# A change to a kernel

A Trainium2 kernel in raw Bass. Each change is traced through the code before it is run; then its result is given, and at the end why.

## The inputs

The reference program's inputs, by name, type and shape:

~~~text
x: float32 [16, 512, 384]
adj: float32 [16, 512, 512]
L0_gnn_Wq: float32 [384, 384]
L0_gnn_bq: float32 [384]
L0_gnn_Wk: float32 [384, 384]
L0_gnn_bk: float32 [384]
L0_gnn_Wv: float32 [384, 384]
L0_gnn_bv: float32 [384]
L0_gnn_beta: float32 []
L1_gnn_Wl: float32 [2, 384, 384]
L1_gnn_bl: float32 [2, 384]
L1_gnn_Ws: float32 [2, 384, 384]
L1_gnn_bs: float32 [2, 384]
L1_gnn_Wr: float32 [2, 384, 384]
L1_gnn_br: float32 [2, 384]
L1_gnn_ln_w: float32 [2, 384]
L1_gnn_ln_b: float32 [2, 384]
~~~

## The kernel

This version passes the check below. Parts that the changes do not touch are left out, as marked.

~~~python
import concourse.bass as bass
from concourse import mybir
from contextlib import ExitStack
F32 = mybir.dt.float32
F32R = mybir.dt.float32r
ALU = mybir.AluOpType
ACT = mybir.ActivationFunctionType
P = 128
MASKED = 9.0e15
LN_EPS = 1e-5
GCN_LN_EPS = 1e-12
GCN_SUM_EPS = 1e-10
def cols(t, size=P):
    return slice(t * size, (t + 1) * size)
TERMS = [(1, 0), (0, 1), (0, 0)]
def attention_phase(nc, x, adj, wq, bq, wk, bk, wv, bv, beta, x1_out):
    NB, N, D = x.shape
    H, HD = 12, 32
    R, C = N // P, D // P
    HG = P // HD
    G = H // HG
    UN = G * R * HG
    QSCALE = -1.0 / float(HD) ** 0.5
# ... lines 24 to 26 left out
    with ExitStack() as ctx:
        def sb(name, shape, dt=F32):
            return ctx.enter_context(nc.sbuf_tensor(name, shape, dt))
        def pb(name, shape):
            return ctx.enter_context(nc.psum_tensor(name, shape, F32))
        def sem(name):
            return ctx.enter_context(nc.semaphore(name))
# ... lines 34 to 40 left out
        ident = sb("a_ident", [P, P])
# ... lines 42 to 49 left out
        h_part = [h_hi, h_lo]
        qk_src = sb("a_qk_src", [P, 2, 4, N], F32R)
        stack = sb("a_stack", [P, H, 2, N], F32R)
        STACKED = [(0, 2), (0, 3), (1, 2), (1, 3)]
        v_sb = sb("a_v", [P, 2, R, D])
        adj_raw = sb("a_adj_raw", [P, R, N])
        neg_adj = sb("a_neg_adj", [P, 2, R, N])
        probs = sb("a_probs", [P, 4, N])
        neg_max = sb("a_neg_max", [P, UN])
        row_sum = sb("a_row_sum", [P, 2, R, H])
# ... lines 60 to 63 left out
        ps_scores = [pb(f"a_ps_scores{i}", [P, N]) for i in range(2)]
# ... lines 65 to 69 left out
        settled_sp, settled_pool, settled_dve = sem("a_settled_sp"), sem("a_settled_pool"), sem("a_settled_dve")
        setup = sem("a_setup")
        x_in, adj_in = sem("a_x_in"), sem("a_adj_in")
        neg_steps, neg_ready = sem("a_neg_steps"), sem("a_neg_ready")
# ... lines 74 to 79 left out
        v_mm, v_ready = sem("a_v_mm"), sem("a_v_ready")
        scores_mm, shifted, exp_done = sem("a_scores_mm"), sem("a_shifted"), sem("a_exp_done")
        pt_mm, pt_by_act, pt_by_dve = sem("a_pt_mm"), sem("a_pt_by_act"), sem("a_pt_by_dve")
        pv_mm, ctx_t_ready = sem("a_pv_mm"), sem("a_ctx_t_ready")
        inv_ready, out_mm, out_scaled = sem("a_inv_ready"), sem("a_out_mm"), sem("a_out_scaled")
        x1_added, x1_stored = sem("a_x1_added"), sem("a_x1_stored")
        def by_dve(u):
            return u % 3 == 2
        def act_moved(u):
            return 2 * (u // 3) + min(u % 3 + 1, 2)
        def dve_moved(u):
            return (u + 1) // 3
        ACT_MOVES, DVE_MOVES = act_moved(UN - 1), dve_moved(UN - 1)
        def unit(u):
            return u // (R * HG), u // HG % R, (u // (R * HG)) * HG + u % HG
        DMAS_PER_GROUP = HG * len(STACKED)
        QK_STEPS = {1: 0, 2: 10}
        OUT_STEP = 6
        STATS_STEP, Z_STEP, HT_STEP = 18, 22, 25
        QK0_STEP = 28
        V_STEP = 34
        T_LAG, PV_LAG = 3, 7
        V_BANK = OUT_BANK = [2, 0, 1, 2]
        def walk(eng, body):
            body(0, 0, False, True, True)
            with eng.Fori(0, (NB - 2) // 2) as i:
                body(i * 2 + 1, 1, True, True, True)
                body(i * 2 + 2, 0, True, True, True)
            body(NB - 1, 1, True, True, False)
            body(NB, 0, True, False, False)
        block = ctx.enter_context(nc.Block())
        @block.sync
        def _(sp):
# ... lines 113 to 123 left out
            def stack_group(b, par, t):
                sp.wait_ge(qk_hi, b * 2 * G + 2 * t + 2)
                sp.sem_inc(settled_sp, 1)
                sp.wait_ge(qk_lo, b * 2 * G + 2 * t + 2)
                sp.sem_inc(settled_sp, 1)
                ring = (par + t) % 2
                for j in range(HG):
                    for s, (q, k) in enumerate(STACKED):
                        sp.dma_start(
                            stack[cols(s, HD), t * HG + j, :, :].bitcast(F32),
                            qk_src[cols(j, HD), ring, q:k + 1:k - q, :].bitcast(F32),
                        ).then_inc(stack_in[t], 16)
            def body(b, par, prev, cur, nxt):
                c = b + 1
                if cur:
                    if prev:
                        sp.wait_ge(scores_mm, b * UN - UN + 2 * R * HG)
                        sp.sem_inc(settled_sp, 1)
                    stack_group(b, par, 1)
                if prev:
                    for r in range(R):
                        sp.wait_ge(x1_added, b * R - R + r + 1)
                        sp.sem_inc(settled_sp, 1)
                        sp.dma_start(x1_v[b - 1][:, r], x1_sb[:, r]).then_inc(x1_stored, 16)
                if nxt:
                    sp.sem_inc(settled_sp, 1)
                    sp.dma_start(x_sb[:, 1 - par], x_v[c]).then_inc(x_in, 16)
                    if prev:
                        sp.wait_ge(x1_stored, b * R * 16)
                        sp.sem_inc(settled_sp, 1)
                    sp.wait_ge(neg_ready, b + 1)
                    sp.sem_inc(settled_sp, 1)
                    sp.dma_start(adj_raw[:, :, :], adj_v[c]).then_inc(adj_in, 16)
                if cur:
                    if prev:
                        sp.wait_ge(scores_mm, b * UN)
                        sp.sem_inc(settled_sp, 1)
                    stack_group(b, par, 2)
                if nxt:
                    sp.wait_ge(scores_mm, b * UN + R * HG)
                    sp.sem_inc(settled_sp, 1)
                    stack_group(c, 1 - par, 0)
# ... lines 166 to 200 left out
            def body(b, par, prev, cur, nxt):
                if prev:
                    for r in range(R):
                        pool.wait_ge(out_scaled, b * R - R + r + 1)
                        pool.tensor_tensor(x1_sb[:, r], x1_sb[:, r], x_sb[:, 1 - par, r], ALU.add
                                           ).then_inc(x1_added, 1)
                if nxt:
                    prepare(b + 1, 1 - par, False)
# ... lines 209 to 212 left out
            def transpose_h(c, ch):
                for r in range(R):
                    last = nc.tensor.transpose(ps_mm[ch][:, cols(r)], z[:, r, cols(ch)], ident[:, :])
                last.then_inc(ht_mm, 1)
            def project_qk(t, m, ch):
                for n, (a, h) in enumerate(TERMS):
                    last = nc.tensor.matmul(ps_mm[m][:, :], w_part[a][:, m, ch, cols(t)], h_part[h][:, ch, :],
                                            start=(ch == 0 and n == 0), stop=(ch == C - 1 and n == 2))
                if ch == C - 1:
                    last.then_inc(qk_mm, 1)
            def project_v(r, ch):
                for n, (h, a) in enumerate(TERMS):
                    last = nc.tensor.matmul(ps_mm[V_BANK[r]][:, 0:D], h_part[h][:, ch, cols(r)],
                                            w_part[a][:, 2, ch, :],
                                            start=(ch == 0 and n == 0), stop=(ch == C - 1 and n == 2))
                if ch == C - 1:
                    last.then_inc(v_mm, 1)
            def v_bank_free(c, r):
                if r == 0:
                    pe.wait_ge(h_lo_ready, c * C + C)
                elif r == 3:
                    pe.wait_ge(v_ready, c * R + 1)
                else:
                    pe.wait_ge(qk_lo, c * 2 * G + r)
# ... lines 237 to 338 left out
        def _(act):
            def relu_h(c, ch):
                act.wait_ge(ht_mm, c * C + ch + 1)
                act.activation(h_hi[:, ch, :], ps_mm[ch][:, :], ACT.Relu).then_inc(h_hi_ready, 1)
            def move_qk(b, par, t, m, prev):
                act.wait_ge(qk_mm, b * 2 * G + 2 * t + m + 1)
                if m == 0:
                    if t == 2:
                        act.wait_ge(stack_in[0], b * 16 * DMAS_PER_GROUP + 16 * DMAS_PER_GROUP)
                    elif prev:
                        act.wait_ge(stack_in[t + 1], b * 16 * DMAS_PER_GROUP)
                act.activation(qk_src[:, (par + t) % 2, 2 * m, :], ps_mm[m][:, :], ACT.Identity,
                               bias=bias_qk[:, m, t:t + 1]).then_inc(qk_hi, 1)
            def body(b, par, prev, cur, nxt):
                for n in range(UN if cur else PV_LAG):
                    for t, at in QK_STEPS.items():
                        if cur and n in (at + 3, at + 6):
                            move_qk(b, par, t, (n - at) // 3 - 1, prev)
                    if nxt:
                        if HT_STEP < n <= HT_STEP + C:
                            relu_h(b + 1, n - HT_STEP - 1)
                        if n in (QK0_STEP + 3, QK0_STEP + 6):
                            move_qk(b + 1, 1 - par, 0, (n - QK0_STEP) // 3 - 1, True)
                    if cur:
                        t, r, h = unit(n)
                        act.wait_ge(shifted, b * UN + n + 1)
                        act.activation(probs[:, n % 4, :], probs[:, n % 4, :], ACT.Exp, scale=-1.0,
                                       bias=neg_max[:, n:n + 1], accum_out=row_sum[:, par, r, h:h + 1]
                                       ).then_inc(exp_done, 1)
                    u = n - T_LAG
                    if not by_dve(u) and ((u >= 0 and cur) or (u < 0 and prev)):
                        act.wait_ge(pt_mm, b * UN + u + 1)
                        if u // HG >= 2 or prev:
                            act.wait_ge(pv_mm, b * G * R + u // HG - 1)
                        act.activation(probs_t[:, u % 8, :, :], ps_probs_t[u % 2][:, :].rearrange(
                            "p (k q) -> p k q", k=R), ACT.Copy).then_inc(pt_by_act, 1)
                    g = (n - 1 - PV_LAG) // HG
                    if (n - 1 - PV_LAG) % HG == 0 and g % R == R - 1 and ((g >= 0 and cur) or (g == -1 and prev)):
                        t = g % (G * R) // R
                        act.wait_ge(pv_mm, b * G * R + g + 1)
                        if g >= 0:
                            act.wait_ge(out_mm, b * R)
                        act.activation(ctx_t[:, t, :], ps_ctx[:, :], ACT.Copy).then_inc(ctx_t_ready, 1)
            for ch in range(C):
                relu_h(0, ch)
# ... lines 384 to 388 left out
        def _(dve):
# ... lines 390 to 392 left out
            def stats(c, par, r):
                if r == 0:
                    dve.wait_ge(x_in, c * 16 + 16)
                    dve.wait_ge(aggr_done, c * R)
                nc.vector.bn_stats(bn[:, r, :], x_sb[:, par, r]).then_inc(stats_done, 1)
            def aggregate(c, r):
                dve.wait_ge(stats_done, c * R + r + 1)
                if r == 0:
                    dve.wait_ge(z_ready, c * R)
                dve.sem_inc(settled_dve, 1)
                nc.vector.bn_aggr(mean_var[:, r, :], bn[:, r, :]).then_inc(aggr_done, 1)
            def normalise(c, par, r):
                dve.wait_ge(rstd_ready, c + 1)
                dve.wait_ge(ht_mm, c * C)
                nc.vector.tensor_scalar(z[:, r], x_sb[:, par, r], mean_var[:, r, 0:1], rstd[:, r:r + 1],
                                        ALU.subtract, ALU.mult).then_inc(z_ready, 1)
            def split_h(c, ch):
                dve.wait_ge(h_hi_ready, c * C + ch + 1)
                nc.vector.scalar_tensor_tensor(out=h_lo[:, ch, :], in0=ps_mm[ch][:, :], scalar=0.0,
                                               in1=h_hi[:, ch, :].bitcast(F32), op0=ALU.max, op1=ALU.subtract
                                               ).then_inc(h_lo_ready, 1)
            def split_qk(b, par, t, m):
                dve.wait_ge(qk_hi, b * 2 * G + 2 * t + m + 1)
                ring = (par + t) % 2
                nc.vector.scalar_tensor_tensor(out=qk_src[:, ring, 2 * m + 1, :], in0=ps_mm[m][:, :],
                                               scalar=bias_qk[:, m, t:t + 1],
                                               in1=qk_src[:, ring, 2 * m, :].bitcast(F32),
                                               op0=ALU.add, op1=ALU.subtract).then_inc(qk_lo, 1)
            def move_v(c, par, r, prev):
                dve.wait_ge(v_mm, c * R + r + 1)
                if prev:
                    dve.wait_ge(pv_mm, c * G * R - G * R)
                nc.vector.tensor_tensor(v_sb[:, par, r], ps_mm[V_BANK[r]][:, 0:D], bias_v[:, :], ALU.add
                                        ).then_inc(v_ready, 1)
            def body(b, par, prev, cur, nxt):
                c = b + 1
                for n in range(UN if cur else OUT_STEP + R + 1):
                    if cur:
                        t, r, h = unit(n)
                        if n == 0:
                            dve.wait_ge(neg_ready, b + 1)
                        dve.wait_ge(scores_mm, b * UN + n + 1)
                        if prev or n >= 4:
                            dve.wait_ge(pt_mm, b * UN + n - 3)
                        dve.sem_inc(settled_dve, 1)
                        nc.vector.tensor_tensor_reduce(
                            out=probs[:, n % 4, :], in0=ps_scores[n % 2][:, :], in1=neg_adj[:, par, r],
                            scale=1.0, scalar=3.0e38, op0=ALU.add, op1=ALU.min,
                            accum_out=neg_max[:, n:n + 1]).then_inc(shifted, 1)
                    for t, at in QK_STEPS.items():
                        if cur and n in (at + 4, at + 7):
                            split_qk(b, par, t, (n - at - 1) // 3 - 1)
                    if prev and n == OUT_STEP - 1:
                        dve.wait_ge(exp_done, b * UN)
                        nc.vector.reciprocal(inv_sum[:, :, :], row_sum[:, 1 - par]).then_inc(inv_ready, 1)
                    if prev and OUT_STEP < n <= OUT_STEP + R:
                        r = n - OUT_STEP - 1
                        dve.wait_ge(out_mm, b * R - R + r + 1)
                        if r == 0:
                            dve.wait_ge(inv_ready, b)
                            if not cur:
                                dve.wait_ge(x1_stored, b * R * 16 - R * 16)
                        nc.vector.tensor_tensor(
                            x1_sb[:, r].rearrange("p (h d) -> p h d", d=HD),
                            ps_mm[OUT_BANK[r]][:, 0:D].rearrange("p (h d) -> p h d", d=HD),
                            inv_sum[:, r, :].unsqueeze(2).to_broadcast([P, H, HD]), ALU.mult
                        ).then_inc(out_scaled, 1)
                    if nxt:
                        for r in range(R):
                            if n == STATS_STEP + r // 2:
                                stats(c, 1 - par, r)
                        for r in range(R):
                            if n == STATS_STEP + 1 + r // 2:
                                aggregate(c, r)
                            if n == Z_STEP + r // 2:
                                normalise(c, 1 - par, r)
                        if HT_STEP + 1 < n <= HT_STEP + 1 + C:
                            split_h(c, n - HT_STEP - 2)
                        if n in (QK0_STEP + 4, QK0_STEP + 7):
                            split_qk(c, 1 - par, 0, (n - QK0_STEP - 1) // 3 - 1)
                        if n >= V_STEP + 3 and (n - V_STEP) % 3 == 0 and n <= V_STEP + 3 * R:
                            move_v(c, 1 - par, (n - V_STEP) // 3 - 1, prev)
                    u = n - T_LAG
                    if by_dve(u) and ((u >= 0 and cur) or (-T_LAG <= u < 0 and prev)):
                        dve.wait_ge(pt_mm, b * UN + u + 1)
                        if u // HG >= 2 or prev:
                            dve.wait_ge(pv_mm, b * G * R + u // HG - 1)
                        nc.vector.tensor_copy(probs_t[:, u % 8, :, :], ps_probs_t[u % 2][:, :].rearrange(
                            "p (k q) -> p k q", k=R)).then_inc(pt_by_dve, 1)
# ... lines 482 to 486 left out
            dve.wait_ge(consts_in, 64)
            nc.vector.tensor_scalar(w_raw[:, 0], w_raw[:, 0], QSCALE, None, ALU.mult).then_inc(setup, 1)
            nc.vector.tensor_scalar(bias_qk[:, 0, :], bias_qk[:, 0, :], QSCALE, None, ALU.mult).then_inc(setup, 1)
            nc.vector.tensor_scalar(neg_beta[:, :], neg_beta[:, :], -1.0, None, ALU.mult).then_inc(setup, 1)
            for r in range(R):
                normalise(0, 0, r)
# ... lines 493 to 505 left out
def convolution_phase(nc, x1_in, adj, wl, bl, ws, bs, wr, br, gain, shift, out):
    NB, N, D = x1_in.shape
    L = wl.shape[0]
    R, C = N // P, D // P
    STEPS = 2 * L
    U_SCALE = 1.0 / float(D) ** 0.5
    x1_v = x1_in.rearrange("b (r p) d -> b p r d", p=P)
    out_v = out.rearrange("b (r p) d -> b p r d", p=P)
    adj_v = adj.rearrange("b (r p) n -> b p r n", p=P)
    with ExitStack() as ctx:
        def sb(name, shape, dt=F32):
            return ctx.enter_context(nc.sbuf_tensor(name, shape, dt))
        def pb(name, shape):
            return ctx.enter_context(nc.psum_tensor(name, shape, F32))
        def sem(name):
            return ctx.enter_context(nc.semaphore(name))
        LEFT, RIGHT, SELF = 0, 1, 2
# ... lines 523 to 525 left out
        bias = sb("b_bias", [P, L, 3, D])
# ... lines 527 to 530 left out
        ident = sb("b_ident", [P, P])
# ... lines 532 to 537 left out
        h_part = [h_hi, h_lo]
        h_full = sb("b_h_full", [P, 2, N])
        bn_x = sb("b_bn_x", [P, R, 6])
        mv_x = sb("b_mv_x", [P, R, 2])
        var_x = sb("b_var_x", [P, R])
        rstd_x = sb("b_rstd_x", [P, R])
        adj_sb = sb("b_adj", [P, 2, R, N])
        delta = sb("b_delta", [P, R, N])
        neg_max = sb("b_neg_max", [P, R])
        exp_sum = sb("b_exp_sum", [P, R])
        delta_sum = sb("b_delta_sum", [P, R])
        diag = sb("b_diag", [P, R])
        diag_out = sb("b_diag_out", [P, P])
        denom = sb("b_denom", [P, 3, R])
        full = sb("b_full", [P, 4, D])
# ... lines 553 to 562 left out
        ps_u = [pb(f"b_ps_u{i}", [P, N]) for i in range(2)]
# ... lines 564 to 567 left out
        settled_sp, settled_pool, settled_dve = sem("b_settled_sp"), sem("b_settled_pool"), sem("b_settled_dve")
# ... lines 569 to 571 left out
        adj_loaded = [sem(f"b_adj_loaded{q}") for q in range(2)]
        stats_x, aggr_x = sem("b_stats_x"), sem("b_aggr_x")
        eps_x, rstd_x_ready = sem("b_eps_x"), sem("b_rstd_x_ready")
        z_ready, ht_mm = sem("b_z_ready"), sem("b_ht_mm")
        h_hi_ready, h_full_ready, h_lo_ready = sem("b_h_hi_ready"), sem("b_h_full_ready"), sem("b_h_lo_ready")
        u_mm, u_neg, exp_done = sem("b_u_mm"), sem("b_u_neg"), sem("b_exp_done")
        delta_ready, diag_ready = sem("b_delta_ready"), sem("b_diag_ready")
        denom_steps, denom_ready = sem("b_denom_steps"), sem("b_denom_ready")
        rows_mm, full_ready = sem("b_rows_mm"), sem("b_full_ready")
        rows_hi, rows_lo = sem("b_rows_hi"), sem("b_rows_lo")
        at_mm, at_hi, at_lo, at_diag_ready = sem("b_at_mm"), sem("b_at_hi"), sem("b_at_lo"), sem("b_at_diag_ready")
        mixed_mm, mixed_ready = sem("b_mixed_mm"), sem("b_mixed_ready")
        stats_m, aggr_m = sem("b_stats_m"), sem("b_aggr_m")
# ... lines 585 to 587 left out
        PRODUCTS = [(r, m) for r in range(R) for m in (LEFT, RIGHT, SELF)]
        SPLIT = [(r, m) for r in range(R) for m in (LEFT, RIGHT)]
        AT_AFTER = {4: 0, 6: 1, 8: 2, 10: 3}
        FEATURES_AFTER = {0: (0, 1), 1: (2,)}
        def walk(eng, pair):
            pair(0, False, True)
            with eng.Fori(1, NB // 2 - 1) as i:
                pair(i, True, True)
            pair(NB // 2 - 1, True, False)
# ... lines 597 to 602 left out
        MATRICES = [(l, m) for l in range(L) for m in range(3)]
        block = ctx.enter_context(nc.Block())
        @block.sync
        def _(sp):
# ... lines 607 to 609 left out
            for l in range(L):
                for m, v in enumerate((bl, br, bs)):
                    sp.dma_start(bias[:, l, m, :], v[l].partition_broadcast(P)).then_inc(consts_in, 16)
            sp.dma_start(gain_row[:, :], gain[L - 1].partition_broadcast(P)).then_inc(consts_in, 16)
            sp.dma_start(shift_row[:, :], shift[L - 1].partition_broadcast(P)).then_inc(consts_in, 16)
# ... lines 615 to 617 left out
            def load_x1(b, q, r):
                sp.dma_start(x1[:, q, r], x1_v[b][:, r]).then_inc(x1_loaded[q], 16)
            def load_adj(b, q):
                sp.dma_start(adj_sb[:, q], adj_v[b]).then_inc(adj_loaded[q], 16)
            def pair(i, leading, following):
                for q in range(2):
                    if following:
                        sp.wait_ge(delta_ready, i * STEPS * R + (2 + q) * R + R)
                        sp.sem_inc(settled_sp, 1)
                        load_adj(i * 2 + 2 + q, q)
                    for r in range(R):
                        sp.wait_ge(y_done, i * 2 * R + q * R + r + 1)
                        sp.sem_inc(settled_sp, 1)
                        sp.dma_start(out_v[i * 2 + q][:, r], y[:, r]).then_inc(stored, 16)
                        if following:
                            load_x1(i * 2 + 2 + q, q, r)
# ... lines 634 to 653 left out
            def rstd_of_x(k):
                pool.wait_ge(aggr_x, k * R + R)
                pool.sem_inc(settled_pool, 1)
                pool.tensor_scalar(var_x[:, :], mv_x[:, :, 1], LN_EPS, None, ALU.add).then_inc(eps_x, 1)
                pool.wait_ge(eps_x, k + 1)
                pool.tensor_tensor(rstd_x[:, :], var_x[:, :], minus_half[:, :], ALU.pow
                                   ).then_inc(rstd_x_ready, 1)
            def denominators(e):
                pool.wait_ge(delta_ready, e * R + R)
                pool.wait_ge(var_ready, e * R)
                pool.sem_inc(settled_pool, 1)
                pool.tensor_scalar(denom[:, 0], exp_sum[:, :], GCN_SUM_EPS, None, ALU.mult).then_inc(denom_steps, 1)
                pool.wait_ge(denom_steps, e * 3 + 1)
                pool.tensor_tensor(denom[:, 1], denom[:, 0], delta_sum[:, :], ALU.add).then_inc(denom_steps, 1)
                pool.wait_ge(denom_steps, e * 3 + 2)
                pool.sem_inc(settled_pool, 1)
                pool.tensor_scalar(denom[:, 0], denom[:, 1], GCN_LN_EPS, None, ALU.mult).then_inc(denom_steps, 1)
                pool.wait_ge(denom_steps, e * 3 + 3)
                pool.tensor_tensor(denom[:, 2], denom[:, 0], denom[:, 1], ALU.mult).then_inc(denom_ready, 1)
            def mask_diagonal(e, r):
                pool.wait_ge(at_hi, e * R + r + 1)
                pool.wait_ge(at_lo, e * R + r + 1)
                for side in (LEFT, RIGHT):
                    last = pool.tensor_tensor(at_diag[:, r, side, :, :], at[:, r, :, r, :].bitcast(F32),
                                              masks[:, side, :].unsqueeze(1).to_broadcast([P, 2, P]), ALU.mult)
                last.then_inc(at_diag_ready, 1)
            def rstd_of_mixed(e, r):
                pool.wait_ge(var_ready, e * R + r + 1)
                pool.tensor_tensor(rstd_m[:, r:r + 1], var_m[:, r:r + 1], minus_half[:, 0:1], ALU.pow
                                   ).then_inc(rstd_ready, 1)
            def affine(i, q, r):
                n = i * 2 * R + q * R + r + 1
                pool.wait_ge(y_ready, n)
                pool.tensor_tensor(y[:, r], y[:, r], gain_row[:, :], ALU.mult).then_inc(y_gained, 1)
                pool.wait_ge(y_gained, n)
                pool.tensor_tensor(y[:, r], y[:, r], shift_row[:, :], ALU.add).then_inc(y_shifted, 1)
            def split_rows(e, k):
                r, m = SPLIT[k]
                pool.wait_ge(rows_hi, e * len(SPLIT) + k + 1)
                pool.tensor_tensor(rows[:, m, 1, r, :], full[:, k % 4, :],
                                   rows[:, m, 0, r, :].bitcast(F32), ALU.subtract).then_inc(rows_lo, 1)
# ... lines 695 to 722 left out
        def _(pe):
            pe.wait_ge(const_made, 6)
            pe.wait_ge(weights_in, 16 * len(MATRICES))
            for n, tile in enumerate(raw):
                for c in range(C):
                    if n * C + c >= 2:
                        pe.wait_ge(wt_lo, n * C + c - 1)
                    for o in range(C):
                        last = nc.tensor.transpose(ps_rows[(n * C + c) % 2][:, cols(o)], tile[:, o, cols(c)],
                                                   ident[:, :])
                    last.then_inc(wt_mm, 1)
            def features(e, c, first=False):
                if c == 0:
                    pe.wait_ge(z_ready, e * R + R)
                if c < 2 and not first:
                    pe.wait_ge(at_hi, e * R - 1 + c)
                    pe.wait_ge(at_lo, e * R - 1 + c)
                if c == 2:
                    pe.wait_ge(h_lo_ready, e * C + 1)
                for r in range(R):
                    last = nc.tensor.transpose(ps_t[c % 2][:, cols(r)], z[:, r, cols(c)], ident[:, :])
                last.then_inc(ht_mm, 1)
            def similarities(e):
                pe.wait_ge(h_hi_ready, e * C + C)
                pe.wait_ge(h_lo_ready, e * C + C)
                for r in range(R):
                    pe.wait_ge(u_neg, e * R + max(r - 1, 0))
                    for c in range(C):
                        for n, (a, b) in enumerate(TERMS):
                            last = nc.tensor.matmul(ps_u[r % 2][:, :], h_part[a][:, c, cols(r)], h_part[b][:, c, :],
                                                    start=(c == 0 and n == 0), stop=(c == C - 1 and n == 2))
                    last.then_inc(u_mm, 1)
            def projections(e, l):
                for k, (r, m) in enumerate(PRODUCTS):
                    pe.wait_ge(full_ready, e * len(PRODUCTS) + max(k - 1, 0))
                    for c in range(C):
                        for n, (a, b) in enumerate(TERMS):
                            last = nc.tensor.matmul(ps_rows[k % 2][:, 0:D], h_part[a][:, c, cols(r)],
                                                    w_part[b][:, l, m, c, :],
                                                    start=(c == 0 and n == 0), stop=(c == C - 1 and n == 2))
                    last.then_inc(rows_mm, 1)
                    if k in AT_AFTER:
                        transpose_delta(e, AT_AFTER[k])
            def transpose_delta(e, r):
                pe.wait_ge(delta_ready, e * R + r + 1)
                if r >= 2:
                    pe.wait_ge(at_hi, e * R + r - 1)
                    pe.wait_ge(at_lo, e * R + r - 1)
                else:
                    pe.wait_ge(h_lo_ready, e * C + C)
                for k in range(R):
                    last = nc.tensor.transpose(ps_t[r % 2][:, cols(k)], delta[:, r, cols(k)], ident[:, :])
                last.then_inc(at_mm, 1)
            def mix(e, r):
                if r == 0:
                    pe.wait_ge(rows_lo, e * len(SPLIT) + len(SPLIT) - 1)
                if r == R - 1:
                    pe.wait_ge(rows_lo, e * len(SPLIT) + len(SPLIT))
                pe.wait_ge(at_diag_ready, e * R + r + 1)
                pe.wait_ge(mixed_ready, e * R + max(r - 1, 0))
                blocks = [(LEFT if k > r else RIGHT, k, at[:, r, :, k, :]) for k in range(R) if k != r]
                blocks += [(side, r, at_diag[:, r, side, :, :]) for side in (LEFT, RIGHT)]
                for j, (side, k, weights) in enumerate(blocks):
                    for n, (a, b) in enumerate(TERMS):
                        last = nc.tensor.matmul(ps_mixed[r % 2][:, 0:D], weights[:, a, :], rows[:, side, b, k, :],
                                                start=(j == 0 and n == 0),
                                                stop=(j == len(blocks) - 1 and n == 2))
                last.then_inc(mixed_mm, 1)
            def pair(i, leading, following):
                for s in range(STEPS):
                    e, l = i * STEPS + s, s // 2
                    similarities(e)
                    projections(e, l)
                    for r in range(R):
                        mix(e, r)
                        if s < STEPS - 1 or following:
                            for c in FEATURES_AFTER.get(r, ()):
                                features(e + 1, c)
# ... lines 801 to 804 left out
        def _(act):
            for k in range(len(MATRICES) * C):
                (l, m), c = MATRICES[k // C], k % C
                act.wait_ge(wt_mm, k + 1)
                act.activation(w_hi[:, l, m, c, :], ps_rows[k % 2][:, 0:D], ACT.Copy).then_inc(wt_hi, 1)
            act.wait_ge(consts_in, 16 * (3 * L + 4))
            def features(e, i, s):
                for c in range(C):
# ... lines 813 to 815 left out
                    else:
                        act.wait_ge(h_lo_ready, e * C + max(c - 1, 0))
                        act.activation(h_full[:, c % 2, :], ps_t[c % 2][:, :], ACT.Relu,
                                       bias=shift_col[:, c:c + 1], scale=gain_col[:, c:c + 1]
                                       ).then_inc(h_full_ready, 1)
                        act.activation(h_hi[:, c, :], ps_t[c % 2][:, :], ACT.Relu,
                                       bias=shift_col[:, c:c + 1], scale=gain_col[:, c:c + 1]
                                       ).then_inc(h_hi_ready, 1)
            def exponentials(e, r):
                act.wait_ge(u_neg, e * R + r + 1)
                if r == 0:
                    act.wait_ge(denom_steps, e * 3)
                act.activation(delta[:, r, :], delta[:, r, :], ACT.Exp, scale=-1.0,
                               bias=neg_max[:, r:r + 1], accum_out=exp_sum[:, r:r + 1]
                               ).then_inc(exp_done, 1)
            def split_rows(e, k):
                r, m = SPLIT[k]
                act.wait_ge(full_ready, e * len(PRODUCTS) + PRODUCTS.index((r, m)) + 1)
                if k == 0:
                    act.wait_ge(mixed_mm, e * R)
                act.activation(rows[:, m, 0, r, :], full[:, k % 4, :], ACT.Copy).then_inc(rows_hi, 1)
            def split_weights(e, r):
                act.wait_ge(at_mm, e * R + r + 1)
                if r == 0:
                    act.wait_ge(mixed_mm, e * R)
                act.activation(at[:, r, 0], ps_t[r % 2][:, :].rearrange("p (k q) -> p k q", k=R),
                               ACT.Copy).then_inc(at_hi, 1)
            def pair(i, leading, following):
                for s in range(STEPS):
                    e = i * STEPS + s
                    for r in range(R):
                        exponentials(e, r)
                    for k in range(4):
                        split_rows(e, k)
                    split_weights(e, 0)
                    split_rows(e, 4)
                    split_weights(e, 1)
                    split_rows(e, 5)
# ... lines 854 to 862 left out
        def _(dve):
# ... lines 864 to 869 left out
            def stats_of_x(i, q, r):
                if r == 0:
                    dve.wait_ge(x1_loaded[q], (i * R + R) * 16)
                nc.vector.bn_stats(bn_x[:, r, :], x1[:, q, r]).then_inc(stats_x, 1)
            def moments_of_x(i, q):
                k, e = i * 2 + q, i * STEPS + q
                dve.wait_ge(z_ready, e * R)
                for r in range(R):
                    dve.wait_ge(stats_x, k * R + r + 1)
                    dve.sem_inc(settled_dve, 1)
                    nc.vector.bn_aggr(mv_x[:, r, :], bn_x[:, r, :]).then_inc(aggr_x, 1)
            def scale_x(i, q, r):
                k, e = i * 2 + q, i * STEPS + q
                if r == 0:
                    dve.wait_ge(rstd_x_ready, k + 1)
                    dve.wait_ge(ht_mm, e * C)
                nc.vector.tensor_scalar(z[:, r], x1[:, q, r], mv_x[:, r, 0:1], rstd_x[:, r:r + 1],
                                        ALU.subtract, ALU.mult).then_inc(z_ready, 1)
            def split_features(e, s, c):
                dve.wait_ge(h_hi_ready, e * C + c + 1)
                if s < 2:
                    nc.vector.scalar_tensor_tensor(
                        out=h_lo[:, c, :], in0=ps_t[c % 2][:, :], scalar=0.0,
                        in1=h_hi[:, c, :].bitcast(F32), op0=ALU.max, op1=ALU.subtract).then_inc(h_lo_ready, 1)
                else:
                    nc.vector.tensor_tensor(h_lo[:, c, :], h_full[:, c % 2, :], h_hi[:, c, :].bitcast(F32),
                                            ALU.subtract).then_inc(h_lo_ready, 1)
            def negate_u(e, r):
                dve.wait_ge(u_mm, e * R + r + 1)
                dve.wait_ge(at_mm, e * R)
                dve.wait_ge(diag_ready, e * R)
                nc.vector.tensor_scalar(delta[:, r, :], ps_u[r % 2][:, :], -U_SCALE, None, ALU.mult, ALU.min,
                                        accum_out=neg_max[:, r:r + 1]).then_inc(u_neg, 1)
            def weigh(i, e, q, r):
                dve.wait_ge(exp_done, e * R + r + 1)
                if r == 0:
                    dve.wait_ge(adj_loaded[q], i * 16 + 16)
                    dve.wait_ge(denom_ready, e)
                nc.vector.tensor_tensor_reduce(out=delta[:, r, :], in0=delta[:, r, :], in1=adj_sb[:, q, r],
                                               scale=1.0, scalar=0.0, op0=ALU.mult, op1=ALU.add,
                                               accum_out=delta_sum[:, r:r + 1]).then_inc(delta_ready, 1)
            def take_diagonal(e, r):
                dve.wait_ge(delta_ready, e * R + r + 1)
                dve.wait_ge(diag_ready, e * R + r)
                dve.wait_ge(mixed_ready, e * R)
                nc.vector.tensor_tensor_reduce(out=diag_out[:, :], in0=delta[:, r, cols(r)], in1=ident[:, :],
                                               scale=1.0, scalar=0.0, op0=ALU.mult, op1=ALU.add,
                                               accum_out=diag[:, r:r + 1]).then_inc(diag_ready, 1)
            def add_bias(e, l, k):
                r, m = PRODUCTS[k]
                dve.wait_ge(rows_mm, e * len(PRODUCTS) + k + 1)
                if m == SELF:
                    dve.wait_ge(mixed_ready, e * R)
                    to = own[:, r, :]
                else:
                    n = SPLIT.index((r, m))
                    dve.wait_ge(rows_lo, e * len(SPLIT) + max(n - 3, 0))
                    to = full[:, n % 4, :]
                nc.vector.tensor_tensor(to, ps_rows[k % 2][:, 0:D], bias[:, l, m, :], ALU.add
                                        ).then_inc(full_ready, 1)
            def split_weights(e, r):
                dve.wait_ge(at_hi, e * R + r + 1)
                nc.vector.tensor_tensor(at[:, r, 1], ps_t[r % 2][:, :].rearrange(
                    "p (k q) -> p k q", k=R), at[:, r, 0].bitcast(F32), ALU.subtract).then_inc(at_lo, 1)
            def finish_mix(i, e, s, r):
                dve.wait_ge(mixed_mm, e * R + r + 1)
                dve.wait_ge(diag_ready, e * R + R)
                dve.wait_ge(full_ready, e * len(PRODUCTS) + len(PRODUCTS))
                if r == 0:
                    if s in (1, 2):
                        dve.wait_ge(z_ready, e * R + 2 * R)
                    else:
                        dve.wait_ge(y_ready, i * 2 * R + (R if s == 3 else 0))
                nc.vector.scalar_tensor_tensor(out=mixed[:, r], in0=own[:, r, :], scalar=diag[:, r:r + 1],
                                               in1=ps_mixed[r % 2][:, 0:D], op0=ALU.mult, op1=ALU.add
                                               ).then_inc(mixed_ready, 1)
            def stats_of_mixed(e, r):
                dve.wait_ge(mixed_ready, e * R + r + 1)
                dve.wait_ge(aggr_m, e * R)
                nc.vector.bn_stats(bn_m[:, r, :], mixed[:, r]).then_inc(stats_m, 1)
            def variance_of_mixed(e, r):
                dve.wait_ge(stats_m, e * R + r + 1)
                dve.sem_inc(settled_dve, 1)
                nc.vector.bn_aggr(mv_m[:, r, :], bn_m[:, r, :]).then_inc(aggr_m, 1)
                dve.wait_ge(aggr_m, e * R + r + 1)
                dve.wait_ge(denom_ready, e + 1)
                dve.wait_ge(rstd_ready, e * R)
                nc.vector.tensor_tensor(var_m[:, r:r + 1], mv_m[:, r, 1:2], denom[:, 2, r:r + 1], ALU.add
                                        ).then_inc(var_ready, 1)
            def scale_mixed(i, e, s, r):
                dve.wait_ge(rstd_ready, e * R + r + 1)
                if s < 2:
                    dve.wait_ge(ht_mm, e * C + 2 * C)
                    to, ready = z[:, r], z_ready
                else:
                    dve.wait_ge(stored, (i * 2 * R + (s - 2) * R) * 16)
                    to, ready = y[:, r], y_ready
                nc.vector.tensor_scalar(to, mixed[:, r], mv_m[:, r, 0:1], rstd_m[:, r:r + 1],
                                        ALU.subtract, ALU.mult).then_inc(ready, 1)
            def add_residual(i, q, r):
                dve.wait_ge(y_shifted, i * 2 * R + q * R + r + 1)
                nc.vector.scalar_tensor_tensor(out=y[:, r], in0=y[:, r], scalar=0.0, in1=x1[:, q, r],
                                               op0=ALU.max, op1=ALU.add).then_inc(y_done, 1)
            def moments_of_mixed(i, e, s, r):
                finish_mix(i, e, s, r)
                stats_of_mixed(e, r)
                variance_of_mixed(e, r)
            def left_over(i, e, s):
                def last_scale():
                    scale_mixed(i, e, s, R - 1)
                left = [last_scale]
                if s >= 2:
                    left += [lambda r=r: add_residual(i, s - 2, r) for r in range(R)]
                return left + [lambda: None] * (R + 1 - len(left))
            def pair(i, leading, following):
                for s in range(STEPS):
# ... lines 986 to 992 left out
                    negate_u(e, 0)
                    left[0]()
                    negate_u(e, 1)
                    weigh(i, e, q, 0)
                    negate_u(e, 2)
                    weigh(i, e, q, 1)
                    left[1]()
                    negate_u(e, 3)
                    weigh(i, e, q, 2)
                    add_bias(e, l, 0)
                    weigh(i, e, q, 3)
                    nxt = (i, 1) if s == 0 else (i + 1, 0) if s == STEPS - 1 and following else None
                    for k in range(1, len(PRODUCTS)):
                        add_bias(e, l, k)
# ... lines 1007 to 1043 left out
_INS = ["x", "adj", "L0_gnn_Wq", "L0_gnn_bq", "L0_gnn_Wk", "L0_gnn_bk", "L0_gnn_Wv", "L0_gnn_bv",
        "L0_gnn_beta", "L1_gnn_Wl", "L1_gnn_bl", "L1_gnn_Ws", "L1_gnn_bs", "L1_gnn_Wr", "L1_gnn_br",
        "L1_gnn_ln_w", "L1_gnn_ln_b"]
def kernel(**inputs):
# ... lines 1048 to 1053 left out
    for name in _INS:
# ... lines 1055 to 1057 left out
        args.append(nc.dram_tensor(f"in_{name}_dram", a.shape, _mybir.dt.from_np(a.dtype), kind="ExternalInput").ap())
    shape = arrays["in_x_dram"].shape
    x1 = nc.dram_tensor("x1_dram", shape, _mybir.dt.float32, kind="Internal").ap()
    out = nc.dram_tensor("out_0_dram", shape, _mybir.dt.float32, kind="ExternalOutput").ap()
# ... lines 1062 to 1066 left out
~~~

## The check

Each version is built for the chip and then run in the instruction-level simulator with its race detector on. The run must end, and the outputs must be finite and agree with the reference within bounds. A version can fail by a data race, a semaphore race, a deadlock, NaN or inf, wrong values, a read of memory that it has not written, or a refusal by the build. The simulator fills memory that was never written with NaN and refuses most reads of bytes that still belong to an earlier tile. The race detector takes semaphore waits and drains, with what follows from them, as order. Queue order serves between TensorE's matmuls and transposes, except in the row-tile case below; on another engine it does not order a compute instruction's write after an earlier compute instruction's read, whatever the distance. It also counts as data races, when nothing orders them, two engines on one PSUM bank and 32-partition quadrant, reads included; two matmuls from different row tiles of one tiling mode into one bank and quadrant; and two Pool instructions in which different Q7 cores both read or both write the same 16 partitions, the cores being counted from each operand's start partition. A wait on an engine's compute instruction covers its earlier compute instructions. Most reads of SBUF or PSUM bytes last written under another tensor's name are refused, padding included.

## Change 1, to the kernel above

~~~diff
--- before.py
+++ after.py
@@ -83,19 +83,22 @@
         pv_mm, ctx_t_ready = sem("a_pv_mm"), sem("a_ctx_t_ready")
         inv_ready, out_mm, out_scaled = sem("a_inv_ready"), sem("a_out_mm"), sem("a_out_scaled")
         x1_added, x1_stored = sem("a_x1_added"), sem("a_x1_stored")
+        DVE_UNITS = [2, 5, 8, 11, 14, 17, 20, 23, 26, 29, 32, 35, 38, 41, 44, 47]
         def by_dve(u):
-            return u % 3 == 2
+            return u % UN in DVE_UNITS
+        def dve_moved(u):
+            return sum(v <= u for v in DVE_UNITS) - sum(v - UN > u for v in DVE_UNITS)
         def act_moved(u):
-            return 2 * (u // 3) + min(u % 3 + 1, 2)
-        def dve_moved(u):
-            return (u + 1) // 3
+            return u + 1 - dve_moved(u)
         ACT_MOVES, DVE_MOVES = act_moved(UN - 1), dve_moved(UN - 1)
         def unit(u):
             return u // (R * HG), u // HG % R, (u // (R * HG)) * HG + u % HG
         DMAS_PER_GROUP = HG * len(STACKED)
         QK_STEPS = {1: 0, 2: 10}
         OUT_STEP = 6
-        STATS_STEP, Z_STEP, HT_STEP = 18, 22, 25
+        STATS_STEPS, AGGR_STEPS = [18, 18, 19, 19], [19, 19, 20, 20]
+        Z_STEPS = [22, 22, 23, 23]
+        HT_STEP = 25
         QK0_STEP = 28
         V_STEP = 34
         T_LAG, PV_LAG = 3, 7
@@ -359,12 +362,6 @@
                             relu_h(b + 1, n - HT_STEP - 1)
                         if n in (QK0_STEP + 3, QK0_STEP + 6):
                             move_qk(b + 1, 1 - par, 0, (n - QK0_STEP) // 3 - 1, True)
-                    if cur:
-                        t, r, h = unit(n)
-                        act.wait_ge(shifted, b * UN + n + 1)
-                        act.activation(probs[:, n % 4, :], probs[:, n % 4, :], ACT.Exp, scale=-1.0,
-                                       bias=neg_max[:, n:n + 1], accum_out=row_sum[:, par, r, h:h + 1]
-                                       ).then_inc(exp_done, 1)
                     u = n - T_LAG
                     if not by_dve(u) and ((u >= 0 and cur) or (u < 0 and prev)):
                         act.wait_ge(pt_mm, b * UN + u + 1)
@@ -372,6 +369,12 @@
                             act.wait_ge(pv_mm, b * G * R + u // HG - 1)
                         act.activation(probs_t[:, u % 8, :, :], ps_probs_t[u % 2][:, :].rearrange(
                             "p (k q) -> p k q", k=R), ACT.Copy).then_inc(pt_by_act, 1)
+                    if cur:
+                        t, r, h = unit(n)
+                        act.wait_ge(shifted, b * UN + n + 1)
+                        act.activation(probs[:, n % 4, :], probs[:, n % 4, :], ACT.Exp, scale=-1.0,
+                                       bias=neg_max[:, n:n + 1], accum_out=row_sum[:, par, r, h:h + 1]
+                                       ).then_inc(exp_done, 1)
                     g = (n - 1 - PV_LAG) // HG
                     if (n - 1 - PV_LAG) % HG == 0 and g % R == R - 1 and ((g >= 0 and cur) or (g == -1 and prev)):
                         t = g % (G * R) // R
@@ -427,18 +430,6 @@
             def body(b, par, prev, cur, nxt):
                 c = b + 1
                 for n in range(UN if cur else OUT_STEP + R + 1):
-                    if cur:
-                        t, r, h = unit(n)
-                        if n == 0:
-                            dve.wait_ge(neg_ready, b + 1)
-                        dve.wait_ge(scores_mm, b * UN + n + 1)
-                        if prev or n >= 4:
-                            dve.wait_ge(pt_mm, b * UN + n - 3)
-                        dve.sem_inc(settled_dve, 1)
-                        nc.vector.tensor_tensor_reduce(
-                            out=probs[:, n % 4, :], in0=ps_scores[n % 2][:, :], in1=neg_adj[:, par, r],
-                            scale=1.0, scalar=3.0e38, op0=ALU.add, op1=ALU.min,
-                            accum_out=neg_max[:, n:n + 1]).then_inc(shifted, 1)
                     for t, at in QK_STEPS.items():
                         if cur and n in (at + 4, at + 7):
                             split_qk(b, par, t, (n - at - 1) // 3 - 1)
@@ -459,12 +450,12 @@
                         ).then_inc(out_scaled, 1)
                     if nxt:
                         for r in range(R):
-                            if n == STATS_STEP + r // 2:
+                            if n == STATS_STEPS[r]:
                                 stats(c, 1 - par, r)
                         for r in range(R):
-                            if n == STATS_STEP + 1 + r // 2:
+                            if n == AGGR_STEPS[r]:
                                 aggregate(c, r)
-                            if n == Z_STEP + r // 2:
+                            if n == Z_STEPS[r]:
                                 normalise(c, 1 - par, r)
                         if HT_STEP + 1 < n <= HT_STEP + 1 + C:
                             split_h(c, n - HT_STEP - 2)
@@ -472,6 +463,18 @@
                             split_qk(c, 1 - par, 0, (n - QK0_STEP - 1) // 3 - 1)
                         if n >= V_STEP + 3 and (n - V_STEP) % 3 == 0 and n <= V_STEP + 3 * R:
                             move_v(c, 1 - par, (n - V_STEP) // 3 - 1, prev)
+                    if cur:
+                        t, r, h = unit(n)
+                        if n == 0:
+                            dve.wait_ge(neg_ready, b + 1)
+                        dve.wait_ge(scores_mm, b * UN + n + 1)
+                        if prev or n >= 4:
+                            dve.wait_ge(pt_mm, b * UN + n - 3)
+                        dve.sem_inc(settled_dve, 1)
+                        nc.vector.tensor_tensor_reduce(
+                            out=probs[:, n % 4, :], in0=ps_scores[n % 2][:, :], in1=neg_adj[:, par, r],
+                            scale=1.0, scalar=3.0e38, op0=ALU.add, op1=ALU.min,
+                            accum_out=neg_max[:, n:n + 1]).then_inc(shifted, 1)
                     u = n - T_LAG
                     if by_dve(u) and ((u >= 0 and cur) or (-T_LAG <= u < 0 and prev)):
                         dve.wait_ge(pt_mm, b * UN + u + 1)
@@ -509,6 +512,8 @@
     R, C = N // P, D // P
     STEPS = 2 * L
     U_SCALE = 1.0 / float(D) ** 0.5
+    U_FIRST = [min(r, R - 2) for r in range(R)]
+    U_COPIED = list(range(R - 2))
     x1_v = x1_in.rearrange("b (r p) d -> b p r d", p=P)
     out_v = out.rearrange("b (r p) d -> b p r d", p=P)
     adj_v = adj.rearrange("b (r p) n -> b p r n", p=P)
@@ -543,6 +548,7 @@
         rstd_x = sb("b_rstd_x", [P, R])
         adj_sb = sb("b_adj", [P, 2, R, N])
         delta = sb("b_delta", [P, R, N])
+        u_upper = sb("b_u_upper", [P, len(U_COPIED), (R - 1) * P])
         neg_max = sb("b_neg_max", [P, R])
         exp_sum = sb("b_exp_sum", [P, R])
         delta_sum = sb("b_delta_sum", [P, R])
@@ -575,6 +581,7 @@
         z_ready, ht_mm = sem("b_z_ready"), sem("b_ht_mm")
         h_hi_ready, h_full_ready, h_lo_ready = sem("b_h_hi_ready"), sem("b_h_full_ready"), sem("b_h_lo_ready")
         u_mm, u_neg, exp_done = sem("b_u_mm"), sem("b_u_neg"), sem("b_exp_done")
+        u_copied = sem("b_u_copied")
         delta_ready, diag_ready = sem("b_delta_ready"), sem("b_diag_ready")
         denom_steps, denom_ready = sem("b_denom_steps"), sem("b_denom_ready")
         rows_mm, full_ready = sem("b_rows_mm"), sem("b_full_ready")
@@ -747,10 +754,16 @@
                 pe.wait_ge(h_lo_ready, e * C + C)
                 for r in range(R):
                     pe.wait_ge(u_neg, e * R + max(r - 1, 0))
+                    first = U_FIRST[r] * P
                     for c in range(C):
                         for n, (a, b) in enumerate(TERMS):
-                            last = nc.tensor.matmul(ps_u[r % 2][:, :], h_part[a][:, c, cols(r)], h_part[b][:, c, :],
+                            last = nc.tensor.matmul(ps_u[r % 2][:, first:N], h_part[a][:, c, cols(r)],
+                                                    h_part[b][:, c, first:N],
                                                     start=(c == 0 and n == 0), stop=(c == C - 1 and n == 2))
+                    for k in range(U_FIRST[r]):
+                        pe.wait_ge(u_copied, e * len(U_COPIED) + k + 1)
+                        last = nc.tensor.transpose(ps_u[r % 2][:, cols(k)], u_upper[:, k, cols(r - k - 1)],
+                                                   ident[:, :])
                     last.then_inc(u_mm, 1)
             def projections(e, l):
                 for k, (r, m) in enumerate(PRODUCTS):
@@ -821,6 +834,10 @@
                         act.activation(h_hi[:, c, :], ps_t[c % 2][:, :], ACT.Relu,
                                        bias=shift_col[:, c:c + 1], scale=gain_col[:, c:c + 1]
                                        ).then_inc(h_hi_ready, 1)
+            def copy_u(e, k):
+                act.wait_ge(u_mm, e * R + k + 1)
+                act.activation(u_upper[:, k, 0:(R - 1 - k) * P], ps_u[k % 2][:, (k + 1) * P:N], ACT.Copy
+                               ).then_inc(u_copied, 1)
             def exponentials(e, r):
                 act.wait_ge(u_neg, e * R + r + 1)
                 if r == 0:
@@ -844,6 +861,8 @@
                 for s in range(STEPS):
                     e = i * STEPS + s
                     for r in range(R):
+                        if r in U_COPIED:
+                            copy_u(e, r)
                         exponentials(e, r)
                     for k in range(4):
                         split_rows(e, k)
@@ -996,8 +1015,8 @@
                     weigh(i, e, q, 0)
                     negate_u(e, 2)
                     weigh(i, e, q, 1)
+                    negate_u(e, 3)
                     left[1]()
-                    negate_u(e, 3)
                     weigh(i, e, q, 2)
                     add_bias(e, l, 0)
                     weigh(i, e, q, 3)
~~~

### Trace

1. Hunks in order.
 - `DVE_UNITS`, `by_dve`, `dve_moved`, `act_moved`: the split of moves between ACT and DVE, `pt_by_act`/`pt_by_dve` counts.
 - `STATS_STEPS`, `AGGR_STEPS`, `Z_STEPS`: step lists for `stats`, `aggregate`, `normalise`.
 - ACT body: the Exp of unit n now follows the `probs_t` copy of unit n-3; `shifted`, `exp_done`, `pt_mm`, `pt_by_act`.
 - DVE body: the `tensor_tensor_reduce` block with its waits on `neg_ready`, `scores_mm`, `pt_mm` moves after `split_qk`, scaling, statistics and `move_v`.
 - Convolution: `U_FIRST`, `U_COPIED`, SBUF tensor `u_upper`, semaphore `u_copied`.
 - PE `similarities`: matmuls on columns `first:N`, then transposes from `u_upper` into `ps_u`.
 - ACT `copy_u`: reads `ps_u`, writes `u_upper`; called before `exponentials`.
 - DVE `pair`: `negate_u(e, 3)` and `left[1]()` swap.

2. Unit split. UN = 3*4*4 = 48, and the list is every u with u%3 == 2. For u = -1, -1 % 48 = 47 is listed, as before. `dve_moved(-1)` = 0 - 0 = 0, old 0//3 = 0. `dve_moved(-2)` = 0 - 1 = -1, old -1//3 = -1. `dve_moved(47)` = 16, old 48//3 = 16. `act_moved(47)` = 32, old 2*15 + 2 = 32; `act_moved(-2)` = -1 + 1 = 0, old -2 + 2 = 0. The counts are identical.

3. Step lists. Old: stats at 18 + r//2, aggregate at 19 + r//2, z at 22 + r//2, which gives 18,18,19,19, then 19,19,20,20, then 22,22,23,23. Same numbers, no change.

4. ACT order in attention. Does the copy of n-3 before Exp n close a cycle? Copy u waits on `pt_mm` for u = n-3, which needs Exp n-3, issued three steps earlier. At n = 0 in a `prev` body, u = -3 belongs to the batch before. At n = 47, u = 44 is a DVE unit, so ACT skips it. Nothing printed makes transpose n-3 depend on Exp n. The PE body is left out, so its exact position cannot be read.

5. DVE order in attention. Which work of step n now precedes shift n? At n = 0 none of the moved-ahead blocks fires: the splits come at 5, 8, 14, 17, the reciprocal at 5, the scaling at 7 to 10. So `neg_ready` is still waited on before the scaling writes `x1_sb`. At n = 5, `split_qk` waits on `qk_hi` from ACT step 4 and the reciprocal on `exp_done` b*UN. At n = 37, `move_v` waits on its own `v_mm`. Each carries its own producer wait, and none needs shift n on a printed line. `inv_sum` is rewritten only after `exp_done` b*UN, whose last Exp waited on `shifted` b*UN, issued after the earlier scaling; that write-after-read is ordered.

6. Geometry of the new similarity code. R = 4, so `U_FIRST` = [0, 1, 2, 2] and `U_COPIED` = [0, 1]. `u_upper` is [128, 2, 384] float32, 3072 bytes per partition. `copy_u(0)` writes 384 columns from `ps_u[0][:, 128:512]`; `copy_u(1)` writes 256 from `ps_u[1][:, 256:512]`. Row 1 reads `u_upper[:, 0, 0:128]`, block (0,1). Row 2 reads slot 0 columns 128:256, block (0,2), and slot 1 columns 0:128, block (1,2). Row 3 reads slot 0 columns 256:384 and slot 1 columns 128:256, blocks (0,3) and (1,3). All are written before being read, and in bounds. The TERMS (1,0), (0,1), (0,0) are symmetric under exchange, so the transposed block has the right value.

7. Accumulation bits. The transposes come after the row's last matmul, in columns below `first`. The Trainium skill's PSUM page says a start clears bits, not data, over the bank; no accumulation follows in that row, so finished sums stay. Operands are float32 with `ident`, and TensorE writes PSUM: legal.

8. Reuse of `ps_u`. Row 2 writes `ps_u[0]` after `u_neg` e*4+1; row 1 had already waited on `u_copied` e*2+1 on the same queue, so `copy_u(0)` is over. Row 3 writes `ps_u[1]` after `u_neg` e*4+2, and row 2 had waited on `u_copied` e*2+2. PE against either reader is closed. Reuse of `u_upper` in e+1 waits on `u_mm` beyond row 3 of e, so the transposes have read it.

9. Two readers of one bank. Are `copy_u` and `negate_u` kept apart? Take e = 0, r = 0.
 - ACT: `act.wait_ge(u_mm, e * R + k + 1)`, that is u_mm >= 1, then reads `ps_u[k % 2][:, (k + 1) * P:N]`, bank of `ps_u[0]`, all partitions.
 - DVE: `dve.wait_ge(u_mm, e * R + r + 1)`, also u_mm >= 1, plus `at_mm` >= 0 and `diag_ready` >= 0, then reads `ps_u[r % 2][:, :]`.
 
 `ps_u[0]` is [128, 512] float32, 2 KiB per partition, one whole bank. Both engines are released by the same increment. `u_copied` is waited on only by PE, never by DVE. `u_neg` is waited on by ACT only in `exponentials(e, r)`, and the one for row 0, `exponentials(e, 0)`, follows `copy_u(e, 0)`. Neither read waits on the other.

10. Could another printed wait order them? For e > 0, `at_mm` e*R and `diag_ready` e*R come from the previous step and precede this row's `u_mm`. Lines 986 to 992 before `negate_u(e, 0)` are left out, but `u_copied` is new and every added use is in the diff, so no unchanged line can wait on it; a DVE wait on any other ACT event after `copy_u(e, 0)` would be on `exp_done` or on an event behind that Exp, which itself needs this `negate_u`. For k = 1, `copy_u(e, 1)` follows Exp 0 and needs u_mm >= e*4+2; `negate_u(e, 1)` needs the same count and does not need the copy. The pair recurs on `ps_u[1]`. The Trainium skill's PSUM page states that ScalarE and VectorE reading one bank and quadrant together raise a collision, reads included; the check counts it as a race.

11. Swap of `negate_u(e, 3)` and `left[1]()`. Row 3 needs `u_neg` e*4+2 and both copies, all issued before it. `left[1]()` waits on `y_shifted`, which rests on earlier scaling in `left[0]()`. No cycle appears.

12. Weighing. The attention moves keep their waits and counts, and the transposed blocks are correct in value. The unordered pair in step 9 exists on every schedule, in the first step of the first pair, with no semaphore path between the two PSUM reads. No printed line points to an earlier deadlock or build refusal. The forecast is a data race: a PSUM bank conflict between `copy_u` on ACT and `negate_u` on DVE.

Verdict before the run: it fails with a data race (chance of passing: 4 in 100).

### Result

The version failed with a data race.

~~~text
PsumBankConflict: PSUM bank conflict (core 0): DVE READ(b_ps_u0) and the earlier Activation READ(b_ps_u0) both use PSUM bank 0, partitions 0-31, and nothing orders them: the earlier instruction is Activation instruction #1494 and engine DVE is only synchronized with Activation instructions through #1493.
Prior Instruction I-11963 : ACT Activation wait:S[b_u_mm]>=1 out=[dt.float32@b_u_upper_set:[[768, 128], [1, 384]]] in=[dt.float32@b_ps_u0_set+128:[[512, 128], [1, 384]], 0, 1, 0] func=ActivationFunctionType.Copy  update:S[b_u_copied]++1
Current Instruction I-12767 : DVE TensorScalarPtr wait:S[b_diag_ready]>=0 out=[dt.float32@b_delta_set:[[2048, 128], [1, 512]], dt.float32@b_neg_max_set:[[4, 128], [1, 1]]] in=[dt.float32@b_ps_u0_set:[[512, 128], [1, 512]], -0.051031036307982884] op0=AluOpType.mult reverse0=False op1=AluOpType.min reverse1=False apply_transpose=False is_tensor_scalar_addr=False is_scalar_tensor_tensor=False is_tensor_tensor_scan=False negate_second_output=False  update:S[b_u_neg]++1
~~~

## Trying a fix

Step 9 found it: DVE's `negate_u` (current, I-12767) and ACT's `copy_u` (prior, I-11963, #1494, released by `b_u_mm` >= 1) read `b_ps_u0`, while DVE covers ACT only through #1493. DVE must wait on `u_copied`; step 10's `ps_u[1]` pair needs the same.

~~~diff
--- before.py
+++ after.py
@@ -916,4 +916,6 @@
             def negate_u(e, r):
                 dve.wait_ge(u_mm, e * R + r + 1)
+                if r in U_COPIED:
+                    dve.wait_ge(u_copied, e * len(U_COPIED) + r + 1)
                 dve.wait_ge(at_mm, e * R)
                 dve.wait_ge(diag_ready, e * R)
~~~

Rows 0 and 1 are now negated only after their copies, so both bank pairs are ordered. `copy_u(e, 0)` needs no DVE work of its row; `copy_u(e, 1)` follows Exp 0, which needs only `negate_u(e, 0)`, so no cycle appears. Counts are two per step, all from ACT. Rows 2 and 3 have no ACT reader. The remaining risk is a later fault hidden by the first, perhaps in left-out lines. Chance of passing: 90 in 100.

The patched version passed the check.

The run confirms that `negate_u` behind `u_copied` passes the check; it was not run on a chip. The patch cures the fault and gives up the overlap of the two reads in rows 0 and 1. The `r = 1` half of the wait was not tested alone. The forecast's "which needs only `negate_u(e, 0)`" is false: Exp 0 also has `act.wait_ge(denom_steps, e * 3)`, which rests on the previous step and closes no cycle. Its "DVE must wait on `u_copied`" is too strong: the rule asks only that the two reads be ordered, so ACT could instead wait on `u_neg` for the same row before each copy. That order was not run.

## Why change 1 failed

The rule is the check's, and the PSUM page states it too: two engines may not use one bank and quadrant unordered, reads included. Before the change only DVE read `ps_u` on the printed lines.

A chip would be harmed where the reads overlap: the PSUM page measured ScalarE and VectorE reads colliding, with error 1004 and mostly wrong data (not run for this kernel).

The trace in hindsight. Steps 9 and 10 decided it.

Step 11 is false in "which rests on earlier scaling in `left[0]()`": `left[0]` runs `scale_mixed` for row R-1 = 3, while `left[1]` is `add_residual` for row 0 when the left-over step has s >= 2, so its `y_shifted` count rests on row 0's scaling, whose call is in left-out lines. Otherwise `left[1]` does nothing.

Step 5 is false in "the splits come at 5, 8, 14, 17" and in "At n = 5, `split_qk` waits on `qk_hi` from ACT step 4": `n in (at + 4, at + 7)` with `QK_STEPS = {1: 0, 2: 10}` gives 4, 7, 14 and 17, so the first `split_qk` comes at n = 4 and waits on the `move_qk` of ACT step 3. Its conclusion that none of these blocks fires at n = 0 stands.

Step 4 left the transpose's position open because the PE body is not printed. The patched version keeps the new ACT order and passed, so that order brings no deadlock in the check, though the position stays unread. The recurrence on `ps_u[1]` follows from the code; no run showed it.

To carry over. When a change adds a second engine that reads or writes a PSUM bank and quadrant, check that one engine's access is ordered after the completion of the other's, directly or through a chain of waits. A wait that both engines share on the matmul before them does not order them against each other.
